# Routed feed-forward stage: pad-row writes shared between two DMA queues, and the vector engine's per-tile bank loads and scatter indices rescheduled

A Trainium2 kernel in raw Bass, reviewed for correctness before it was run.

## The reference

~~~python
import numpy as np
import jax
import jax.numpy as jnp
def _softmax(x, axis=-1):
    return jax.nn.softmax(x, axis=axis)
def _gelu(x):
    return jax.nn.gelu(x, approximate=True)
def _silu(x):
    return jax.nn.silu(x)
def _sigmoid(x):
    return jax.nn.sigmoid(x)
def _layernorm(x, axis=-1, eps=1e-05):
    m = jnp.mean(x, axis=axis, keepdims=True)
    v = jnp.var(x, axis=axis, keepdims=True)
    return (x - m) / jnp.sqrt(v + eps)
def _scatter_add(tgt, idx, src, axis=0):
    return tgt.at[idx].add(src)
def _segment_sum(src, seg, n):
    return jax.ops.segment_sum(src, seg, n)
kernel_name = 'mk_seq_postln_d1_jaxref_r8_235fc1'
def setup_inputs(seed: int=0):
    np.random.seed(seed)
    _w = jnp.asarray
    def _L0_attn_setup():
        import jax, jax.numpy as jnp
        import numpy as np
        B, N, D, H = (4, 256, 128, 8)
        HD = D // H
        TEMPER = 1.0
        LN_EPS = 1e-05
        def _leaky(x):
            return jnp.where(x > 0, x, 0.01 * x)
        key = jax.random.key(seed)
        ks = jax.random.split(key, 6)
        return {'h': jax.random.normal(ks[0], (B, N, D), dtype=jnp.float32), 'Wl': jax.random.normal(ks[1], (D, D), dtype=jnp.float32) * D ** (-0.5), 'Wr': jax.random.normal(ks[2], (D, D), dtype=jnp.float32) * D ** (-0.5), 'att_l': jax.random.normal(ks[3], (1, HD), dtype=jnp.float32) * HD ** (-0.5), 'att_r': jax.random.normal(ks[4], (1, HD), dtype=jnp.float32) * HD ** (-0.5), 'Wf': jax.random.normal(ks[5], (D, D), dtype=jnp.float32) * D ** (-0.5), 'ln_gamma': jnp.ones((D,), dtype=jnp.float32), 'ln_beta': jnp.zeros((D,), dtype=jnp.float32)}
    _L0_attn_in = _L0_attn_setup()
    def _L0_ffn_setup():
        import jax, jax.numpy as jnp
        import numpy as np
        D_MODEL = 128
        D_HIDDEN = 512
        NUM_BANKS = 16
        NUM_SELECTED = 2
        key = jax.random.key(seed)
        ks = jax.random.split(key, 7)
        s = 0.02
        return {'tensor': jax.random.normal(ks[0], (4, 128, D_MODEL), dtype=jnp.float32), 'Wr': jax.random.normal(ks[1], (D_MODEL, NUM_BANKS), dtype=jnp.float32) * s, 'br': jnp.zeros((NUM_BANKS,), dtype=jnp.float32), 'W1': jax.random.normal(ks[2], (NUM_BANKS, D_MODEL, D_HIDDEN), dtype=jnp.float32) * s, 'b1': jnp.zeros((NUM_BANKS, D_HIDDEN), dtype=jnp.float32), 'W2': jax.random.normal(ks[3], (NUM_BANKS, D_HIDDEN, D_MODEL), dtype=jnp.float32) * s, 'b2': jnp.zeros((NUM_BANKS, D_MODEL), dtype=jnp.float32)}
    _L0_ffn_in = _L0_ffn_setup()
    _d = {'L0_attn_h': _L0_attn_in['h'], 'L0_attn_Wl': _L0_attn_in['Wl'], 'L0_attn_Wr': _L0_attn_in['Wr'], 'L0_attn_att_l': _L0_attn_in['att_l'], 'L0_attn_att_r': _L0_attn_in['att_r'], 'L0_attn_Wf': _L0_attn_in['Wf'], 'L0_attn_ln_gamma': _L0_attn_in['ln_gamma'], 'L0_attn_ln_beta': _L0_attn_in['ln_beta'], 'L0_ffn_Wr': _L0_ffn_in['Wr'], 'L0_ffn_br': _L0_ffn_in['br'], 'L0_ffn_W1': _L0_ffn_in['W1'], 'L0_ffn_b1': _L0_ffn_in['b1'], 'L0_ffn_W2': _L0_ffn_in['W2'], 'L0_ffn_b2': _L0_ffn_in['b2']}
    _x0 = _d['L0_attn_h']
    _d['L0_attn_h'] = jax.random.normal(jax.random.fold_in(jax.random.key(seed), 1), (8, 256, 128), dtype=_x0.dtype)
    del _x0
    return _d
def reference(L0_attn_h, L0_attn_Wl, L0_attn_Wr, L0_attn_att_l, L0_attn_att_r, L0_attn_Wf, L0_attn_ln_gamma, L0_attn_ln_beta, L0_ffn_Wr, L0_ffn_br, L0_ffn_W1, L0_ffn_b1, L0_ffn_W2, L0_ffn_b2):
    def _L0_attn_ref(h, Wl, Wr, att_l, att_r, Wf, ln_gamma, ln_beta):
        import jax, jax.numpy as jnp
        import numpy as np
        B, N, D, H = (4, 256, 128, 8)
        HD = D // H
        TEMPER = 1.0
        LN_EPS = 1e-05
        def _leaky(x):
            return jnp.where(x > 0, x, 0.01 * x)
        b, n, d = h.shape
        fl = (h @ Wl.T).reshape(b, n, H, HD).transpose(0, 2, 1, 3)
        fr = (h @ Wr.T).reshape(b, n, H, HD).transpose(0, 2, 1, 3)
        sl = jnp.einsum('bhnd,d->bhn', _leaky(fl), att_l[0])
        sr = jnp.einsum('bhnd,d->bhn', _leaky(fr), att_r[0])
        score = (sl[:, :, :, None] + sr[:, :, None, :]) / TEMPER
        p = jax.nn.softmax(score, axis=-1)
        ctx = jnp.einsum('bhnm,bhmd->bhnd', p, fr)
        h_sa = ctx.transpose(0, 2, 1, 3).reshape(b, n, d)
        fh = h_sa @ Wf.T
        y = h + fh
        mu = jnp.mean(y, axis=-1, keepdims=True)
        var = jnp.mean(jnp.square(y - mu), axis=-1, keepdims=True)
        return (y - mu) * jax.lax.rsqrt(var + LN_EPS) * ln_gamma + ln_beta
    def _L0_ffn_ref(tensor, Wr, br, W1, b1, W2, b2):
        import jax, jax.numpy as jnp
        import numpy as np
        D_MODEL = 128
        D_HIDDEN = 512
        NUM_BANKS = 16
        NUM_SELECTED = 2
        logits = jnp.einsum('bsd,de->bse', tensor, Wr) + br
        probs = jax.nn.softmax(logits, axis=-1)
        topv, topi = jax.lax.top_k(probs, NUM_SELECTED)
        gate = jnp.sum(jax.nn.one_hot(topi, NUM_BANKS, dtype=tensor.dtype) * topv[..., None], axis=-2)
        h = jax.nn.relu(jnp.einsum('bsd,edh->bseh', tensor, W1) + b1)
        y = jnp.einsum('bseh,ehm->bsem', h, W2) + b2
        out = jnp.einsum('bse,bsem->bsm', gate, y)
        return out
    x = L0_attn_h
    x = _layernorm(x + _L0_attn_ref(x, L0_attn_Wl, L0_attn_Wr, L0_attn_att_l, L0_attn_att_r, L0_attn_Wf, L0_attn_ln_gamma, L0_attn_ln_beta), axis=-1)
    x = _layernorm(x + _L0_ffn_ref(x, L0_ffn_Wr, L0_ffn_br, L0_ffn_W1, L0_ffn_b1, L0_ffn_W2, L0_ffn_b2), axis=-1)
    return x
_drawn_inputs = setup_inputs
def setup_inputs(seed=0):
    import zlib
    import numpy as np
    out = dict(_drawn_inputs(seed))
    spreads = {'L0_attn_ln_gamma': (1.0, 0.2),
     'L0_attn_ln_beta': (0.0, 0.1),
     'L0_ffn_br': (0.0, 0.619),
     'L0_ffn_b1': (0.0, 0.8),
     'L0_ffn_b2': (0.0, 0.625)}
    factors = {'L0_attn_Wl': 8.0,
     'L0_attn_att_l': 8.0,
     'L0_ffn_Wr': 3.81,
     'L0_ffn_W1': 7.143,
     'L0_ffn_W2': 5.526}
    for name, (base, spread) in spreads.items():
        noise = np.random.default_rng([zlib.crc32(name.encode()), seed]).standard_normal(out[name].shape)
        drawn = base * np.exp(spread * noise) if base else spread * noise
        out[name] = jnp.asarray(drawn.astype(out[name].dtype))
    for name, factor in factors.items():
        out[name] = (out[name] * factor).astype(out[name].dtype)
    return out
~~~

## The kernel before

This version passed the check below.

Parts that the change does not touch are left out, as marked.

~~~python
import numpy as np
import concourse.bass as bass
from concourse import mybir
from contextlib import ExitStack
P = 128
B, N, D = 8, 256, 128
H, HD = 8, 16
E, F = 16, 512
TOK = B * N
NT = TOK // P
NCH = 4
TC = NT // NCH
CW = TC * P
FC = F // P
K2 = 2
Q = (TOK * K2 + E * (P - 1)) // P
LN_EPS = 1e-5
REGION = TOK + P
REG_T = REGION // P
XROWS = E * REGION + P
W = D + 3
DEPTH = 4
YROWS = K2 * TOK + Q * P
def columns(widths):
    at, out = 0, {}
    for name, w in widths:
        out[name] = (at, at + w)
        at += w
    return out, at
PCOLS0, PW0 = columns([("wr_t", D), ("wl_t", D), ("att_r", 1), ("att_l", 1)])
PCOLS, PW = columns([("wf_t", D), ("gamma", D), ("beta", D), ("gate_w", E), ("gate_b", E), ("b1_t", E * FC)])
CCOLS0, CWID0 = columns([("same_head", D), ("head_of", H), ("head_first", H)])
CCOLS, CWID = columns([("ident", P), ("before", P), ("token", NT), ("iota_e", E), ("dump", Q), ("pad_row", 3),
                       ("region", E), ("bank_before", E * E), ("tile_floor", E * E), ("tile", 1), ("start", E),
                       ("minus_half", TC)])
def shape_constants():
# ... lines 37 to 49 left out
    put("dump", P * np.arange(Q)[None])
    put("pad_row", np.concatenate([K2 * TOK + p, np.full_like(p, -1), np.ones_like(p)], axis=1))
    put("region", REGION * e[None])
    put("bank_before", (e[None, :] < e[:, None]).reshape(1, -1))
    put("tile_floor", np.broadcast_to(P * e[None, :], (E, E)).reshape(1, -1))
# ... lines 55 to 58 left out
def routed_block(nc, h, h_t, first_params, params, first_consts, consts, w1, w2, b2, out, x_rows, y_rows):
    f32, bf16, f16 = mybir.dt.float32, mybir.dt.bfloat16, mybir.dt.float16
    i32, u32 = mybir.dt.int32, mybir.dt.uint32
    ALU, ACT, AX = mybir.AluOpType, mybir.ActivationFunctionType, mybir.AxisListType.X
    ctx = ExitStack()
    with ctx:
        def sb(name, shape, dt=f32):
            return ctx.enter_context(nc.sbuf_tensor(name, shape, dt))
        def sem(name):
            return ctx.enter_context(nc.semaphore(name))
# ... lines 69 to 73 left out
        h_sb = sb("h_sb", [P, NT, D])
        ht_sb = sb("ht_sb", [D, TOK])
        w1_sb = sb("w1_sb", [D, E * F])
        w2_sb = sb("w2_sb", [P, E * F])
# ... lines 78 to 121 left out
        slot = sb("slot", [P, NT * K2], i32)
        pads_at = sb("pads_at", [1, E], i32)
        pad_rows = sb("pad_rows", [P, W])
        ntl = sb("ntl", [P, E])
        cmp = sb("cmp", [P, E * E])
# ... lines 127 to 133 left out
        tile_row = sb("tile_row", [1, Q], i32)
        bank = sb("bank", [1, Q + DEPTH], i32)
        dst = sb("dst", [P, Q], i32)
        xg = sb("xg", [P, DEPTH, W])
        xt = sb("xt", [D, 2, P])
        yo = sb("yo", [P, DEPTH, D])
        first = sb("first", [P, 1])
        sent = sb("sent", [P, 1])
# ... lines 142 to 145 left out
        bk = [ctx.enter_context(nc.psum_tensor(f"bank{i}", [P, 512], f32)) for i in range(8)]
# ... lines 147 to 155 left out
        ones_ready, blocks_ready, before_ready = sem("ones_ready"), sem("blocks_ready"), sem("before_ready")
        hbeta_ready, tags_ready = sem("hbeta_ready"), sem("tags_ready")
        dve_link, pool_link, tag_link = sem("dve_link"), sem("pool_link"), sem("tag_link")
        fr_ready, fl_ready = sem("fr_ready"), sem("fl_ready")
        low_r_ready, pos_l_ready = sem("low_r_ready"), sem("pos_l_ready")
        leaky_r_ready, leaky_l_ready = sem("leaky_r_ready"), sem("leaky_l_ready")
        sr_ready, negmax_ready, col_ready, csumd_ready = (
            sem("sr_ready"), sem("negmax_ready"), sem("col_ready"), sem("csumd_ready"))
        sl_ready, g_ready, g_copied = sem("sl_ready"), sem("g_ready"), sem("g_copied")
        d1_ready, row_ready = sem("d1_ready"), sem("row_ready")
        scale_ready, scale_t_ready, scale_t_copied = sem("scale_ready"), sem("scale_t_ready"), sem("scale_t_copied")
        fh_ready, y_ready = sem("fh_ready"), sem("y_ready")
        mv_ready = [sem(f"mv_ready{n}") for n in range(3)]
        rstd_ready = [sem(f"rstd_ready{n}") for n in range(3)]
        yn_ready, z_ready, x1_ready = sem("yn_ready"), sem("z_ready"), sem("x1_ready")
        x1t_ready, x1t_copied = sem("x1t_ready"), sem("x1t_copied")
        lg_ready, both_ready, rank_ready, rank_read = (
            sem("lg_ready"), sem("both_ready"), sem("rank_ready"), sem("rank_read"))
        exin_ready, exo_ready = sem("exin_ready"), sem("exo_ready")
        slot_ready, dispatched, pads_at_ready, pads_ready, pads_out = (
            sem("slot_ready"), sem("dispatched"), sem("pads_at_ready"), sem("pads_ready"), sem("pads_out"))
        row_bank_ready, tiles_turned, tiles_ready = sem("row_bank_ready"), sem("tiles_turned"), sem("tiles_ready")
        x_in = [sem(f"x_in{k}") for k in range(DEPTH)]
        scattered = [sem(f"scattered{k}") for k in range(DEPTH)]
        xt_done, xt_copied, dst_ready = sem("xt_done"), sem("xt_copied"), sem("dst_ready")
        w1_ready, up_low, up_high = sem("w1_ready"), sem("up_low"), sem("up_high")
        relu_dve, relu_act = sem("relu_dve"), sem("relu_act")
        down_done, yo_ready = sem("down_done"), sem("yo_ready")
        y_in = [sem(f"y_in{j}") for j in range(NCH)]
        y1_scaled, y1_added, res_ready, out_done = sem("y1_scaled"), sem("y1_added"), sem("res_ready"), sem("out_done")
        block = ctx.enter_context(nc.Block())
        h_v = h.rearrange("b (p u) d -> p b (u d)", u=2)
        out_v = out.rearrange("b (p u) d -> p b (u d)", u=2)
        yb_v = y_rows[0:TOK, :].rearrange("(b p u) d -> p b (u d)", p=P, u=2)
        ya_v = y_rows[TOK:2 * TOK, :].rearrange("(b p u) d -> p b (u d)", p=P, u=2)
        def by_batch(t, j):
            return t[:, TC * j:TC * (j + 1), :].rearrange("p (b u) d -> p b (u d)", u=2)
        def tiles(j):
            return slice(TC * j, TC * (j + 1))
        def by_tile(a):
            return a[:, :].rearrange("p (t d) -> p t d", t=TC)
        def loop(engine, step):
            full = Q // DEPTH
            for k in range(DEPTH):
                step(k, k, 0)
            with engine.Fori(1, full) as i:
                for k in range(DEPTH):
                    step(DEPTH * i + k, k, i)
            for q in range(DEPTH * full, Q):
                step(q, q % DEPTH, full)
        def known(q):
            return isinstance(q, int)
        def wave(stages):
            for r in range(NCH + len(stages) - 1):
                for k in reversed(range(len(stages))):
                    if stages[k] is not None and 0 <= r - k < NCH:
                        stages[k](r - k)
        @block.sync
        def _(sp):
            sp.dma_start(par0[:, :], first_params[:, :]).then_inc(par0_in, 16)
            for j in range(NCH):
                sp.dma_start(ht_sb[:, j * CW:(j + 1) * CW], h_t[:, j * CW:(j + 1) * CW]).then_inc(ht_in[j], 16)
            for j in range(NCH):
                sp.dma_start(by_batch(h_sb, j), h_v[:, 2 * j:2 * j + 2, :]).then_inc(h_in[j], 16)
            for e in range(0, E, 4):
                sp.dma_start(w1_sb[:, e * F:(e + 4) * F], w1[:, e * F:(e + 4) * F]).then_inc(w_in, 16)
                sp.dma_start(w2_sb[:, e * F:(e + 4) * F], w2[:, e * F:(e + 4) * F]).then_inc(w_in, 16)
            sp.dma_start(b2_sb[:, :], b2.partition_broadcast(P)).then_inc(b2_in, 16)
            sp.wait_ge(pads_ready, 1)
            sp.dma_start(x_rows[E * REGION:E * REGION + P, :], pad_rows[:, :]).then_inc(pads_out, 16)
            sp.wait_ge(pads_at_ready, 1)
            for e in range(E):
                at = sp.value_load(pads_at[0:1, e:e + 1], min_val=e * REGION, max_val=e * REGION + TOK)
                sp.dma_start(x_rows[bass.ds(at, P), :], pad_rows[:, :]).then_inc(pads_out, 16)
            sp.wait_ge(tiles_ready, 1)
            sp.wait_ge(dispatched, 16 * NT * K2)
            sp.wait_ge(pads_out, 16 * (E + 1))
            def fetch(q, k, i):
                at = sp.value_load(tile_row[0:1, bass.ds(q, 1)], min_val=0, max_val=E * REGION)
                if not known(q) or q >= DEPTH:
                    sp.wait_ge(xt_done, q - DEPTH + 1)
                    sp.wait_ge(dst_ready, q - DEPTH + 1)
                sp.dma_start(xg[:, k, :], x_rows[bass.ds(at, P), :]).then_inc(x_in[k], 16)
            loop(sp, fetch)
            for k in range(DEPTH):
                sp.wait_ge(scattered[k], 16 * len(range(k, Q, DEPTH)))
            for j in range(NCH):
                sp.dma_start(by_batch(ya, j), ya_v[:, 2 * j:2 * j + 2, :]).then_inc(y_in[j], 16)
                sp.dma_start(by_batch(yb, j), yb_v[:, 2 * j:2 * j + 2, :]).then_inc(y_in[j], 16)
            for j in range(NCH):
                sp.wait_ge(res_ready, j + 1)
                sp.dma_start(out_v[:, 2 * j:2 * j + 2, :], by_batch(res, j)).then_inc(out_done, 16)
            sp.wait_ge(out_done, 16 * NCH)
        @block.scalar
        def _(act):
            act.dma_start(con0[:, :], first_consts[:, :]).then_inc(con0_in, 16)
            act.dma_start(con[:, :], consts[:, :]).then_inc(con_in, 16)
            act.dma_start(par[:, :], params[:, :]).then_inc(par_in, 16)
            def project(j):
                s = j % 2
                act.wait_ge(fr_ready, j + 1)
                if j >= 2:
                    act.wait_ge(sr_ready, j - 1)
                nc.scalar.activation(leaky_r[:, s, :], ps_fr[s][:, :], ACT.Copy, scale=0.01).then_inc(low_r_ready, 1)
                act.wait_ge(fl_ready, j + 1)
                if j >= 2:
                    act.wait_ge(sl_ready, j - 1)
                nc.scalar.activation(neg_l[:, s, :], ps_fl[:, :], ACT.Relu, scale=-0.01)
                nc.scalar.activation(leaky_l[:, s, :], ps_fl[:, :], ACT.Relu).then_inc(pos_l_ready, 1)
            def attend(j):
                s = j % 2
                act.wait_ge(negmax_ready, j + 1)
                if j >= 2:
                    act.wait_ge(csumd_ready, j - 1)
                for b in range(2):
                    nc.scalar.activation(col[:, s, b * N:(b + 1) * N], ps_sr[:, b * N:(b + 1) * N], ACT.Exp,
                                         bias=stat[:, j, b:b + 1],
                                         accum_out=stat[:, j, 2 + b:3 + b]).then_inc(col_ready, 1)
            def weigh(j):
                s = j % 2
                act.wait_ge(g_ready, j + 1)
                if j >= 2:
                    act.wait_ge(fh_ready, j - 1)
                nc.scalar.activation(g_sb[:, s, :, :].rearrange("h b d -> h (b d)"), ps_g[0:H, 0:2 * D],
                                     ACT.Copy).then_inc(g_copied, 1)
                act.wait_ge(d1_ready, j + 1)
                nc.scalar.activation(row[:, :], d1[:, :], ACT.Exp).then_inc(row_ready, 1)
            def mix(j):
                act.wait_ge(scale_t_ready, j + 1)
                nc.scalar.activation(scale_t[:, j % 2, :], ps_mix[0:H, :], ACT.Copy).then_inc(scale_t_copied, 1)
            def normalise(n, dst_, x, j, done):
                act.wait_ge(rstd_ready[n], j + 1)
                for t in range(TC):
                    ins = nc.scalar.activation(dst_[:, TC * j + t, :], x[:, TC * j + t, :], ACT.Identity,
                                               scale=rstd[:, n, j, t:t + 1], bias=shift[:, n, j, t:t + 1])
                ins.then_inc(done, 1)
            def norm1(j):
                normalise(0, x1, x1, j, yn_ready)
            def norm2(j):
                normalise(1, x1, x1, j, x1_ready)
            def logits(j):
                act.wait_ge(x1t_ready, j + 1)
                nc.scalar.activation(x1t[:, j % 2, :], ps_rt[:, :], ACT.Copy).then_inc(x1t_copied, 1)
                act.wait_ge(exin_ready, j + 1)
                nc.scalar.activation(exo[:, tiles(j), :], exin[:, tiles(j), :], ACT.Exp).then_inc(exo_ready, 1)
            wave([project, attend, weigh, mix, norm1, norm2, logits, None])
            held = [act.alloc_register(f"act_bank{k}") for k in range(2)]
            def load_w1(q, k):
                act.reg_load(held[k % 2], bank[0:1, bass.ds(q, 1)])
                e = act.snap(held[k % 2], min_val=0, max_val=E - 1)
                nc.scalar.activation(w1_now[:, k % 2, :], w1_sb[:, bass.ds(e * F, F)], ACT.Copy).then_inc(w1_ready, 1)
            def relu_high(q, k):
                e = act.snap(held[k % 2], min_val=0, max_val=E - 1)
                act.wait_ge(up_high, q + 1)
                if not known(q) or q >= 2:
                    act.wait_ge(down_done, q - 1)
                for c in range(FC // 2, FC):
                    ins = nc.scalar.activation(hid[:, k % 2, c, :],
                                               ps_h[k % 2][1][:, (c % 2) * P:(c % 2 + 1) * P], ACT.Relu,
                                               bias=views["b1_t"][:, bass.ds(e * FC + c, 1)])
                ins.then_inc(relu_act, 1)
            act.wait_ge(w_in, 16 * E // 2)
            act.wait_ge(tiles_ready, 1)
            load_w1(0, 0)
            def step(q, k, i):
                if not known(q) or q + 1 < Q:
                    load_w1(q + 1, k + 1)
                relu_high(q, k)
            loop(act, step)
            for j in range(NCH):
                act.wait_ge(y_in[j], 32)
                for t in range(TC * j, TC * (j + 1)):
                    ins = nc.scalar.activation(ya[:, t, :], ya[:, t, :], ACT.Copy, scale=g12[:, t, 0:1])
                ins.then_inc(y1_scaled, 1)
                if j:
                    normalise(2, res, ya, j - 1, res_ready)
            normalise(2, res, ya, NCH - 1, res_ready)
        @block.gpsimd
        def _(pool):
            links = [0]
            def link(ins):
                links[0] += 1
                ins.then_inc(pool_link, 1)
                pool.wait_ge(pool_link, links[0])
            nc.gpsimd.memset(ones[:, :], 1.0)
            nc.gpsimd.memset(ones_bf[:, :], 1.0).then_inc(ones_ready, 1)
            nc.gpsimd.memset(pad_rows[:, 0:D], 0.0)
            nc.gpsimd.memset(x1_rows[:, :, D + 2:D + 3], 0.0)
            pool.wait_ge(con_in, 16)
            nc.gpsimd.tensor_copy(pad_rows[:, D:W], views["pad_row"]).then_inc(pads_ready, 1)
            nc.gpsimd.tensor_copy(x1_rows[:, :, D:D + 1], views["token"].unsqueeze(2)).then_inc(tags_ready, 1)
            def rsqrt(n, j):
                pool.wait_ge(mv_ready[n], j + 1)
                nc.gpsimd.tensor_scalar(shift[:, n, j, :], mv[:, n, j, :, 0], -1.0, None, ALU.mult)
                link(nc.gpsimd.tensor_scalar(ve[:, n, j, :], mv[:, n, j, :, 1], LN_EPS, None, ALU.add))
                link(nc.gpsimd.tensor_tensor(rstd[:, n, j, :], ve[:, n, j, :], views["minus_half"], ALU.pow))
                nc.gpsimd.tensor_tensor(shift[:, n, j, :], shift[:, n, j, :], rstd[:, n, j, :],
                                        ALU.mult).then_inc(rstd_ready[n], 1)
            def project(j):
                s = j % 2
                pool.wait_ge(pos_l_ready, j + 1)
                nc.gpsimd.tensor_tensor(leaky_l[:, s, :], leaky_l[:, s, :], neg_l[:, s, :],
                                        ALU.subtract).then_inc(leaky_l_ready, 1)
                if j == 0:
                    pool.wait_ge(par_in, 16)
                    pool.wait_ge(con_in, 16)
                pool.wait_ge(h_in[j], 16)
                nc.gpsimd.tensor_tensor(h_beta[:, tiles(j), :], h_sb[:, tiles(j), :],
                                        views["beta"].unsqueeze(1).to_broadcast([P, TC, D]),
                                        ALU.add).then_inc(hbeta_ready, 1)
            def mix(j):
                rsqrt(0, j)
            def norm1(j):
                pool.wait_ge(yn_ready, j + 1)
                link(nc.gpsimd.tensor_tensor(x1[:, tiles(j), :], x1[:, tiles(j), :],
                                             views["gamma"].unsqueeze(1).to_broadcast([P, TC, D]), ALU.mult))
                pool.wait_ge(hbeta_ready, j + 1)
                nc.gpsimd.tensor_tensor(x1[:, tiles(j), :], x1[:, tiles(j), :], h_beta[:, tiles(j), :],
# ... lines 374 to 376 left out
            def dispatch(j):
# ... lines 378 to 380 left out
                for t in range(TC * j, TC * (j + 1)):
                    for c in range(K2):
                        nc.gpsimd.indirect_dma_start(
                            x_rows[:, :], bass.IndirectOffsetOnAxis(ap=slot[:, K2 * t + c:K2 * t + c + 1], axis=0),
                            x1_rows[:, t, :], None).then_inc(dispatched, 16)
            wave([project, None, None, mix, norm1, norm2, None, dispatch])
            for q in range(Q):
                pool.wait_ge(yo_ready, q + 1)
                nc.gpsimd.indirect_dma_start(y_rows[:, :], bass.IndirectOffsetOnAxis(ap=dst[:, q:q + 1], axis=0),
                                             yo[:, q % DEPTH, :], None).then_inc(scattered[q % DEPTH], 16)
            for j in range(NCH):
                pool.wait_ge(y1_scaled, j + 1)
# ... lines 393 to 398 left out
        def _(dve):
# ... lines 400 to 469 left out
            def logits(j):
                T = tiles(j)
                if j == 0:
                    dve.wait_ge(par_in, 16)
                dve.wait_ge(lg_ready, j + 1)
                link(nc.vector.tensor_tensor(lg[:, T, :], ps_lg.rearrange("p (t e) -> p t e", t=TC),
                                             views["gate_b"].unsqueeze(1).to_broadcast([P, TC, E]), ALU.add))
                for t in range(TC * j, TC * (j + 1)):
                    ins = nc.vector.max(top[:, t, :], lg[:, t, :])
                link(ins)
                for t in range(TC * j, TC * (j + 1)):
                    ins = nc.vector.max_index(topi[:, t, :], top[:, t, :], lg[:, t, :])
                link(ins)
                link(nc.vector.tensor_tensor(
                    pick[:, T, :, :], views["iota_e"].unsqueeze(1).unsqueeze(1).to_broadcast([P, TC, K2, E]),
                    topi[:, T, 0:K2].unsqueeze(3).to_broadcast([P, TC, K2, E]), ALU.is_equal))
                nc.vector.tensor_tensor(both[:, T, :], pick[:, T, 0, :], pick[:, T, 1, :],
                                        ALU.add).then_inc(both_ready, 1)
                nc.vector.tensor_tensor(exin[:, T, 0:E], lg[:, T, :], top[:, T, 0:1].to_broadcast([P, TC, E]),
                                        ALU.subtract)
                nc.vector.tensor_tensor(exin[:, T, E:E + 1], top[:, T, 1:2], top[:, T, 0:1],
                                        ALU.subtract).then_inc(exin_ready, 1)
                nc.vector.tensor_copy(x1_rows[:, T, D + 1:D + 2], topi[:, T, 0:1])
                dve.wait_ge(rank_ready, j + 1)
                nc.vector.tensor_tensor(
                    rsel[:, :, :, :], pick[:, T, :, :],
                    ps_rank[:, 0:TC * E].rearrange("p (t e) -> p t e", t=TC).unsqueeze(2)
                    .to_broadcast([P, TC, K2, E]), ALU.mult).then_inc(rank_read, 1)
                if j == NCH - 1:
                    nc.vector.tensor_tensor(pads_at[:, :], ps_count[0:1, :], views["region"][0:1, :],
                                            ALU.add).then_inc(pads_at_ready, 1)
                    link(nc.vector.tensor_tensor(by_bank(cmp), by_bank(views["tile_floor"]),
                                                 ps_count.unsqueeze(2).to_broadcast([P, E, E]), ALU.is_lt))
            def by_bank(a):
                return a[:, :].rearrange("p (e k) -> p e k", e=E)
            def place(j):
                T = tiles(j)
                T2 = slice(TC * K2 * j, TC * K2 * (j + 1))
                dve.wait_ge(rank_read, j + 1)
                ranks = rankf[:, j % 2, :]
                link(nc.vector.tensor_reduce(ranks, rsel[:, :, :, :].rearrange("p t k e -> p (t k) e"), AX, ALU.add))
                nc.vector.scalar_tensor_tensor(slot[:, T2].rearrange("p (t k) -> p t k", k=K2), topi[:, T, 0:K2],
                                               float(REGION), ranks.rearrange("p (t k) -> p t k", k=K2),
                                               ALU.mult, ALU.add).then_inc(slot_ready, 1)
                dve.wait_ge(exo_ready, j + 1)
                link(nc.vector.tensor_reduce(esum[:, T], exo[:, T, 0:E], AX, ALU.add))
                link(nc.vector.reciprocal(g12[:, T, 0], esum[:, T]))
                link(nc.vector.tensor_tensor(g12[:, T, 1], exo[:, T, E], g12[:, T, 0], ALU.mult))
            wave([project, attend, weigh, mix, None, norm2, logits, place])
            link(nc.vector.tensor_reduce(ntl[:, :], by_bank(cmp), AX, ALU.add))
            link(nc.vector.tensor_tensor(by_bank(cmp), by_bank(views["bank_before"]),
                                         ntl[:, :].unsqueeze(1).to_broadcast([P, E, E]), ALU.mult))
            link(nc.vector.tensor_reduce(off[:, :], by_bank(cmp), AX, ALU.add))
            nc.vector.tensor_scalar(start[:, :], off[:, :], -1.0, None, ALU.mult)
            link(nc.vector.tensor_tensor(endt[:, :], off[:, :], ntl[:, :], ALU.add))
            nc.vector.tensor_tensor(start[:, :], start[:, :], views["start"], ALU.add)
            link(nc.vector.tensor_scalar(past[:, :], endt[:, :], views["tile"], None, ALU.is_le))
            link(nc.vector.scalar_tensor_tensor(within[:, :], off[:, :], views["tile"], past[:, :], ALU.is_le,
                                                ALU.subtract))
            nc.vector.scalar_tensor_tensor(junk_e[:, 0, :], start[:, :], 1.0, within[:, :], ALU.mult, ALU.mult,
                                           accum_out=row_bank[:, 0:1])
            nc.vector.scalar_tensor_tensor(junk_e[:, 1, :], views["iota_e"], 1.0, within[:, :], ALU.mult, ALU.mult,
                                           accum_out=row_bank[:, 1:2]).then_inc(row_bank_ready, 1)
            dve.wait_ge(tiles_turned, 1)
            nc.vector.tensor_scalar(tile_row[:, :], ps_tiles[0:1, 0:Q], float(E * REG_T), float(P), ALU.add, ALU.mult)
            nc.vector.tensor_copy(bank[:, 0:Q], ps_tiles[0:1, Q:2 * Q]).then_inc(tiles_ready, 1)
            held = [dve.alloc_register(f"dve_bank{k}") for k in range(DEPTH)]
            def copy_xt(q, k):
                dve.wait_ge(xt_done, q + 1)
                nc.vector.tensor_copy(xt[:, k % 2, :], ps_x[k % 2][:, 0:P]).then_inc(xt_copied, 1)
            def index(q, k):
                dve.reg_load(held[k % DEPTH], bank[0:1, bass.ds(q, 1)])
                e = dve.snap(held[k % DEPTH], min_val=0, max_val=E - 1)
                tag = xg[:, k % DEPTH, :]
                if not known(q) or q:
                    dve.wait_ge(dst_ready, q)
                nc.vector.tensor_scalar(first[:, :], tag[:, D + 1:D + 2], views["iota_e"][:, bass.ds(e, 1)],
                                        float(TOK), ALU.is_equal, ALU.mult)
                link_in_loop(nc.vector.scalar_tensor_tensor(sent[:, :], tag[:, D + 2:D + 3],
                                                            views["dump"][:, bass.ds(q, 1)],
                                                            tag[:, D:D + 1], ALU.mult, ALU.add), q)
                nc.vector.tensor_tensor(dst[:, bass.ds(q, 1)], first[:, :], sent[:, :], ALU.add).then_inc(dst_ready, 1)
            def link_in_loop(ins, q):
                ins.then_inc(tag_link, 1)
                dve.wait_ge(tag_link, q + 1)
            def relu_low(q, k):
                e = dve.snap(held[k % DEPTH], min_val=0, max_val=E - 1)
                dve.wait_ge(up_low, q + 1)
                for c in range(FC // 2):
                    ins = nc.vector.tensor_scalar(hid[:, k % 2, c, :], ps_h[k % 2][0][:, c * P:(c + 1) * P],
                                                  views["b1_t"][:, bass.ds(e * FC + c, 1)], 0.0, ALU.add, ALU.max)
                ins.then_inc(relu_dve, 1)
            def copy_y(q, k, i):
                e = dve.snap(held[k], min_val=0, max_val=E - 1)
                dve.wait_ge(down_done, q + 1)
                if not known(q) or q >= DEPTH:
                    dve.wait_ge(scattered[k], 16 * i)
                nc.vector.tensor_tensor(yo[:, k, :], ps_y[k % 2][:, 0:D], b2_sb[:, bass.ds(e * D, D)],
                                        ALU.add).then_inc(yo_ready, 1)
            dve.wait_ge(b2_in, 16)
            for q in range(2):
                copy_xt(q, q)
                index(q, q)
            relu_low(0, 0)
            def step(q, k, i):
                if not known(q) or q + 2 < Q:
                    copy_xt(q + 2, k + 2)
                    index(q + 2, k + 2)
                if not known(q) or q + 1 < Q:
                    relu_low(q + 1, k + 1)
                copy_y(q, k, i)
            loop(dve, step)
            for j in range(NCH):
                dve.wait_ge(y_in[j], 32)
                dve.wait_ge(y1_added, j + 1)
                for t in range(TC * j, TC * (j + 1)):
                    ins = nc.vector.scalar_tensor_tensor(ya[:, t, :], yb[:, t, :], g12[:, t, 1:2], ya[:, t, :],
                                                         ALU.mult, ALU.add)
                link(ins)
                moments(2, ya, j)
        @block.tensor
        def _(pe):
            ident = views["ident"]
            def project(j):
                s = j % 2
                if j == 0:
                    pe.wait_ge(par0_in, 16)
                pe.wait_ge(ht_in[j], 16)
                rows = ht_sb[:, j * CW:(j + 1) * CW]
                if j >= 2:
                    pe.wait_ge(csumd_ready, j - 1)
                nc.tensor.matmul(ps_fr[s][:, :], views["wr_t"], rows, start=True, stop=True).then_inc(fr_ready, 1)
                if j:
                    pe.wait_ge(pos_l_ready, j)
                nc.tensor.matmul(ps_fl[:, :], views["wl_t"], rows, start=True, stop=True).then_inc(fl_ready, 1)
            def attend(j):
                if j == 0:
                    pe.wait_ge(blocks_ready, 1)
                else:
                    pe.wait_ge(col_ready, 2 * j)
                pe.wait_ge(leaky_r_ready, j + 1)
                nc.tensor.matmul(ps_sr[:, :], att_r_blk[:, :], leaky_r[:, j % 2, :], start=True,
                                 stop=True).then_inc(sr_ready, 1)
            def weigh(j):
                s = j % 2
                if j == 0:
                    pe.wait_ge(ones_ready, 1)
                    pe.wait_ge(par_in, 16)
                else:
                    pe.wait_ge(d1_ready, j)
                    pe.wait_ge(g_copied, j)
                pe.wait_ge(leaky_l_ready, j + 1)
                for t in range(TC):
                    nc.tensor.matmul(ps_sl[:, H * t:H * (t + 1)], leaky_l[:, s, t * P:(t + 1) * P],
                                     att_l_blk[:, :], start=True, stop=True)
                pe.wait_ge(csumd_ready, j + 1)
                nc.tensor.matmul(ps_stat, ones[:, :], statd[:, s, :, :].rearrange("p k h -> p (k h)"), start=True,
                                 stop=True).then_inc(sl_ready, 1)
                for b in range(2):
                    ins = nc.tensor.matmul(ps_g[0:H, b * D:(b + 1) * D], csumd[:, s, b, :], views["wf_t"],
                                           start=True, stop=True)
                ins.then_inc(g_ready, 1)
            def mix(j):
                s = j % 2
                if j == 0:
                    pe.wait_ge(con_in, 16)
                else:
                    pe.wait_ge(y_ready, j)
                pe.wait_ge(scale_ready, j + 1)
                for t in range(TC):
                    ins = nc.tensor.transpose(ps_mix[0:H, t * P:(t + 1) * P], scale[:, s, t, :], ident)
                ins.then_inc(scale_t_ready, 1)
                pe.wait_ge(g_copied, j + 1)
                pe.wait_ge(scale_t_copied, j + 1)
                for t in range(TC):
                    ins = nc.tensor.matmul(ps_mix[:, t * P:(t + 1) * P], scale_t[:, s, t * P:(t + 1) * P],
                                           g_sb[:, s, t // 2, :], start=True, stop=True)
                ins.then_inc(fh_ready, 1)
            def logits(j):
                if j:
                    pe.wait_ge(rank_read, j)
                pe.wait_ge(x1_ready, j + 1)
# ... lines 652 to 676 left out
            ins.then_inc(tiles_turned, 1)
            held = [pe.alloc_register(f"pe_bank{k}") for k in range(2)]
            def turn_x(q, k, i):
                pe.wait_ge(x_in[k % DEPTH], 16 * (i + 1))
                nc.tensor.transpose(ps_x[k % 2][:, 0:P], xg[:, k % DEPTH, 0:D], ident).then_inc(xt_done, 1)
            def up(q, k):
                pe.wait_ge(xt_copied, q + 1)
# ... lines 684 to 691 left out
            def down(q, k):
                e = pe.snap(held[k % 2], min_val=0, max_val=E - 1)
                pe.wait_ge(relu_dve, q + 1)
                for c in range(FC):
                    if c == FC // 2:
                        pe.wait_ge(relu_act, q + 1)
                    ins = nc.tensor.matmul(ps_y[k % 2][:, 0:D], hid[:, k % 2, c, :],
                                           w2_sb[:, bass.ds(e * F + c * P, P)], start=c == 0, stop=c == FC - 1)
                ins.then_inc(down_done, 1)
            pe.wait_ge(w_in, 16 * E // 2)
# ... lines 702 to 705 left out
            def step(q, k, i):
                if not known(q) or q + 2 < Q:
                    turn_x(q + 2, k + 2, i + (k + 2) // DEPTH)
                if not known(q) or q + 1 < Q:
                    up(q + 1, k + 1)
                pe.reg_load(held[k % 2], bank[0:1, bass.ds(q, 1)])
                down(q, k)
            loop(pe, step)
def kernel(L0_attn_h, L0_attn_Wl, L0_attn_Wr, L0_attn_att_l, L0_attn_att_r, L0_attn_Wf, L0_attn_ln_gamma,
# ... lines 715 to 724 left out
    ins = {
        "h": h,
        "h_t": h.reshape(B, P, 2, D).transpose(3, 0, 2, 1).reshape(D, TOK),
        "first_params": np.concatenate([wr.T, wl.T, np.tile(att_r.reshape(-1), H)[:, None],
                                        np.tile(att_l.reshape(-1), H)[:, None]], axis=1),
# ... lines 730 to 739 left out
    aps = [nc.dram_tensor(k, v.shape, mybir.dt.from_np(v.dtype), kind="ExternalInput").ap() for k, v in ins.items()]
    out = nc.dram_tensor("out", (B, N, D), mybir.dt.float32, kind="ExternalOutput").ap()
    x_rows = nc.dram_tensor("x_rows", (XROWS, W), mybir.dt.float32, kind="Internal").ap()
    y_rows = nc.dram_tensor("y_rows", (YROWS, D), mybir.dt.float32, kind="Internal").ap()
    routed_block(nc, *aps, out, x_rows, y_rows)
    r = run_bass_kernel_spmd(nc, [ins], core_ids=[0])
    return r.results[0]["out"]
~~~

## The change

The sixteen per-bank pad writes into `x_rows` are divided between the sync and scalar queues, even banks on one and odd banks on the other, so that issuing them takes less time before the first tile is fetched. In the tile loop the vector engine loads each bank number into a register ahead of use through `hold_bank`. The scatter-index arithmetic moves behind the copies and the relu that feed the tensor engine, so the matmul path no longer waits behind it.

~~~diff
--- before.py
+++ after.py
@@ -223,9 +223,9 @@
             sp.dma_start(b2_sb[:, :], b2.partition_broadcast(P)).then_inc(b2_in, 16)
             sp.wait_ge(pads_ready, 1)
             sp.dma_start(x_rows[E * REGION:E * REGION + P, :], pad_rows[:, :]).then_inc(pads_out, 16)
             sp.wait_ge(pads_at_ready, 1)
-            for e in range(E):
+            for e in range(0, E, 2):
                 at = sp.value_load(pads_at[0:1, e:e + 1], min_val=e * REGION, max_val=e * REGION + TOK)
                 sp.dma_start(x_rows[bass.ds(at, P), :], pad_rows[:, :]).then_inc(pads_out, 16)
             sp.wait_ge(tiles_ready, 1)
             sp.wait_ge(dispatched, 16 * NT * K2)
@@ -298,8 +298,13 @@
                 nc.scalar.activation(x1t[:, j % 2, :], ps_rt[:, :], ACT.Copy).then_inc(x1t_copied, 1)
                 act.wait_ge(exin_ready, j + 1)
                 nc.scalar.activation(exo[:, tiles(j), :], exin[:, tiles(j), :], ACT.Exp).then_inc(exo_ready, 1)
             wave([project, attend, weigh, mix, norm1, norm2, logits, None])
+            act.wait_ge(pads_ready, 1)
+            act.wait_ge(pads_at_ready, 1)
+            for e in range(1, E, 2):
+                at = act.value_load(pads_at[0:1, e:e + 1], min_val=e * REGION, max_val=e * REGION + TOK)
+                act.dma_start(x_rows[bass.ds(at, P), :], pad_rows[:, :]).then_inc(pads_out, 16)
             held = [act.alloc_register(f"act_bank{k}") for k in range(2)]
             def load_w1(q, k):
                 act.reg_load(held[k % 2], bank[0:1, bass.ds(q, 1)])
                 e = act.snap(held[k % 2], min_val=0, max_val=E - 1)
@@ -537,9 +542,8 @@
             def copy_xt(q, k):
                 dve.wait_ge(xt_done, q + 1)
                 nc.vector.tensor_copy(xt[:, k % 2, :], ps_x[k % 2][:, 0:P]).then_inc(xt_copied, 1)
             def index(q, k):
-                dve.reg_load(held[k % DEPTH], bank[0:1, bass.ds(q, 1)])
                 e = dve.snap(held[k % DEPTH], min_val=0, max_val=E - 1)
                 tag = xg[:, k % DEPTH, :]
                 if not known(q) or q:
                     dve.wait_ge(dst_ready, q)
@@ -551,8 +555,10 @@
                 nc.vector.tensor_tensor(dst[:, bass.ds(q, 1)], first[:, :], sent[:, :], ALU.add).then_inc(dst_ready, 1)
             def link_in_loop(ins, q):
                 ins.then_inc(tag_link, 1)
                 dve.wait_ge(tag_link, q + 1)
+            def hold_bank(q, k):
+                dve.reg_load(held[k % DEPTH], bank[0:1, bass.ds(q, 1)])
             def relu_low(q, k):
                 e = dve.snap(held[k % DEPTH], min_val=0, max_val=E - 1)
                 dve.wait_ge(up_low, q + 1)
                 for c in range(FC // 2):
@@ -566,18 +572,22 @@
                     dve.wait_ge(scattered[k], 16 * i)
                 nc.vector.tensor_tensor(yo[:, k, :], ps_y[k % 2][:, 0:D], b2_sb[:, bass.ds(e * D, D)],
                                         ALU.add).then_inc(yo_ready, 1)
             dve.wait_ge(b2_in, 16)
-            for q in range(2):
-                copy_xt(q, q)
-                index(q, q)
+            hold_bank(0, 0)
+            hold_bank(1, 1)
+            copy_xt(0, 0)
+            copy_xt(1, 1)
             relu_low(0, 0)
+            index(0, 0)
             def step(q, k, i):
                 if not known(q) or q + 2 < Q:
                     copy_xt(q + 2, k + 2)
-                    index(q + 2, k + 2)
                 if not known(q) or q + 1 < Q:
                     relu_low(q + 1, k + 1)
+                    index(q + 1, k + 1)
+                if not known(q) or q + 2 < Q:
+                    hold_bank(q + 2, k + 2)
                 copy_y(q, k, i)
             loop(dve, step)
             for j in range(NCH):
                 dve.wait_ge(y_in[j], 32)
~~~

## The check

The check is the build for the chip, then a run in the instruction-level simulator with its race detector on. The run must end, and the outputs must be finite and agree with the reference within bounds. The ways it can end:

A. it passes
B. a data race: two accesses to the same memory (SBUF, PSUM or DRAM) that nothing orders, a PSUM bank conflict among them
C. a semaphore race: a wait that different increments can meet, or an increment or clear that is not ordered with a wait and can change what the wait sees
D. deadlock or hang: instructions wait on each other for ever, whether the build finds the cycle, the simulator stops, or the run times out
E. NaN or inf turns up in an output or on the way
F. wrong values: finite, but they differ from the reference by more than the check allows
G. a read of memory that was never written or still holds another tile's data, or an access out of bounds
H. the build refuses the kernel: no space, an operand or instruction that the hardware rules do not allow, or a check of the builder such as low-precision accumulation
I. the chip stops the program with an error

## The review, before the run

**Pad writes, count.** SP issues one fixed DMA plus e = 0, 2, …, 14, which is 9. ACT issues e = 1, 3, …, 15, which is 8. The 17 × 16 = 272 increments equal `sp.wait_ge(pads_out, 16 * (E + 1))`. Only the full total meets that wait, so two queues sharing the semaphore is sound.

**Pad writes, data.** ACT waits for `pads_ready` (for `pad_rows`) and for `pads_at_ready` (for `pads_at`) before its `value_load`. Destinations start between `e * REGION` and `e * REGION + TOK` and span P rows. Each therefore stays in its own region, and begins after the rows that dispatch fills. Fetches wait for everything.

**Deadlock through ACT.** `pads_at_ready` comes from the vector engine's `logits(3)`. That needs `rank_ready` and nothing that ACT does after its wave. Safe.

**Counts in the tile loop (Q = 47).**
- `copy_xt`: 0 and 1, then q+2 for q = 0..44, which is 47.
- `index`: 0, then q+1 for q = 0..45, which is 47. `dst_ready` and `tag_link` still advance one per tile, in order.
- `relu_low` and `hold_bank` also cover 0..46.

**Register rotation.** At step q the live registers are q, q+1 and q+2, out of four. `hold_bank(4, 4)` in step 2 overwrites `held[0]`, last used by `copy_y(0)` in step 0. Every user takes a fresh `snap`. Safe.

**`xg` reuse.** `fetch(q)` waits for `dst_ready >= q - 3`, which is `index(q-4)`. The vector engine in step q needs `xt_done >= q + 3`, hence `fetch(q+2)`, hence `index(q-2)`, which ran in step q-3. No cycle, and tags are read before the slot is refilled.

**`xt` reuse.** `copy_xt(q+2)` waits for the transpose that PE issues after `up(q)`. Unchanged.

**`dst` against the scatter.** `index(q)` precedes `copy_y(q)` on the vector engine, and Pool waits for `yo_ready >= q + 1`. Safe.

**`first` and `sent`.** They are guarded by `dve.wait_ge(dst_ready, q)` and `link_in_loop`, as before.

**`bank`, least trusted.** The writer is the vector engine: `nc.vector.tensor_copy(bank[:, 0:Q], ps_tiles[0:1, Q:2 * Q]).then_inc(tiles_ready, 1)`. The next instructions on that engine are now `dve.wait_ge(b2_in, 16)`, `hold_bank(0, 0)` and `hold_bank(1, 1)`. The last two run `dve.reg_load(..., bank[0:1, bass.ds(q, 1)])`.

`b2_in` belongs to a weight DMA that SP issues near the start of the kernel. It says nothing about `tiles_ready` and has very likely arrived already. No `dve.wait_ge(tiles_ready, 1)` exists on this path.

Before the change, `copy_xt(0, 0)` came first and waited for `xt_done >= 1`. That implies PE's transpose, the fetch into `xg`, and SP's own `sp.wait_ge(tiles_ready, 1)`. The load in `index` was thus ordered behind the copy by a long chain. The first two loads now precede that chain; later ones follow a `copy_xt` and are covered.

Being on the same engine does not close the gap. The Trainium skill, "VectorE: DVE Perf Modes", classes register operations as handled by the sequencer alone, and reports that the per-op drain does not make a same-engine read-after-write safe without a semaphore. "PSUM — Partial Sum Buffer" adds that the sequencer waits only for dispatch of earlier engine work, not for its completion. The kernel agrees elsewhere: ACT waits for `tiles_ready` before `load_w1(0, 0)`, and `link` guards dependent vector operations.

The loads of `bank[0]` and `bank[1]` therefore race with the write of 47 words that include them. Stale values would select wrong bias columns and `b2` rows for tiles 0 and 1, or give an index outside 0..15. The race detector should report the pair first.

**Build.** ACT gains eight value loads and dynamic DMAs of the form SP already uses. Small risk.

Chances: A 9%, B 77%, C 4%, D 1%, E 1%, F 2%, G 4%, H 2%, I 0%.

Forecast: B

## The result

The version read memory that it had not written, or went out of bounds.

~~~text
RuntimeError: Attempt to read data for sbuf tensor bank (id: 71) accessed memory that's uninitialized
~~~

## The repair

A later version passed the same check. Against the failing version:

~~~diff
--- before.py
+++ after.py
@@ -567,18 +567,19 @@
                 ins.then_inc(relu_dve, 1)
             def copy_y(q, k, i):
                 e = dve.snap(held[k], min_val=0, max_val=E - 1)
                 dve.wait_ge(down_done, q + 1)
                 if not known(q) or q >= DEPTH:
                     dve.wait_ge(scattered[k], 16 * i)
                 nc.vector.tensor_tensor(yo[:, k, :], ps_y[k % 2][:, 0:D], b2_sb[:, bass.ds(e * D, D)],
                                         ALU.add).then_inc(yo_ready, 1)
             dve.wait_ge(b2_in, 16)
+            dve.wait_ge(tiles_ready, 1)
             hold_bank(0, 0)
             hold_bank(1, 1)
             copy_xt(0, 0)
             copy_xt(1, 1)
             relu_low(0, 0)
             index(0, 0)
             def step(q, k, i):
                 if not known(q) or q + 2 < Q:
                     copy_xt(q + 2, k + 2)
~~~

## Why

The fault is in the new prologue of the vector engine's tile loop. The engine writes the bank numbers with

`nc.vector.tensor_copy(bank[:, 0:Q], ps_tiles[0:1, Q:2 * Q]).then_inc(tiles_ready, 1)`

The next lines that do work on that engine are `dve.wait_ge(b2_in, 16)`, `hold_bank(0, 0)` and `hold_bank(1, 1)`. Each `hold_bank` is `dve.reg_load(held[k % DEPTH], bank[0:1, bass.ds(q, 1)])`, so they read `bank[0]` and `bank[1]`.

The only wait between the copy and the loads is on `b2_in`. That semaphore belongs to the `b2` DMA which SP starts before its pad writes and tells nothing about `bank`. A register load need not wait for the datapath's earlier work, so it can read `bank` before the copy has stored anything. In the lines shown, nothing else writes `bank`. The load therefore meets bytes that were never written, and the tool stops with "sbuf tensor bank (id: 71) accessed memory that's uninitialized".

Before the change, each `reg_load` stood in `index`, after `copy_xt`. `copy_xt(0, 0)` waits for `xt_done`, which needs PE's transpose. That needs SP's fetch, which stands behind `sp.wait_ge(tiles_ready, 1)`. The loads were ordered through three engines without a wait of their own. Moving the first two ahead of `copy_xt` took that order away. The `hold_bank(q + 2, k + 2)` calls inside `step` still follow a `copy_xt` and were not exposed.

The repair adds one line, `dve.wait_ge(tiles_ready, 1)`, before `hold_bank(0, 0)`. The increment hangs on the copy that writes `bank`, so passing the wait means that the copy has completed. This cures the order and does not merely silence the check. It cannot block for good: the copy is earlier on the same engine and needs nothing that follows the wait. All later `hold_bank` calls come after it too.

The one-line repair passed. So the pad writes moved to ACT, the later place of `index` and the four-register rotation have nothing to do with the failure; they are unchanged in the passing version.

The message does not say which load tripped it. `hold_bank(0, 0)` comes first in program order, but that is reading, not tool text. Whether the race detector would also have reported the pair, had the run gone on, is not settled.

## On a chip

Probably yes, not run on a chip: the Trainium skill, "VectorE: DVE Perf Modes", says that VectorE's drain does not make a same-engine read-after-write safe without a semaphore, and lists register operations as handled by the sequencer alone. By the code, a leftover value in `held[0]` or `held[1]` could pick wrong `b1_t`, `iota_e` and `b2_sb` columns for tiles 0 and 1, or an index outside those tensors.

## The review in hindsight

The review named the cause exactly: `hold_bank(0, 0)` and `hold_bank(1, 1)` run before anything orders them behind the copy into `bank`, and `b2_in` does not cover it. It even noted that no `dve.wait_ge(tiles_ready, 1)` exists on this path, which is the line the repair adds. It chose letter B, and the result is G.

The step that went wrong is "The race detector should report the pair first". It did not ask what `bank` held when the load ran. "Stale values would select wrong bias columns" may still hold on a chip. In the lines shown, the copy is the only writer of `bank`. A load that runs ahead of that one write finds memory that was never written, and the simulator refuses such a read when it happens. Asking for an earlier writer of `bank[0]` would have given a reason to move weight from B to G, which was given 4%.

The closings of the pad counts, register rotation, `xg` reuse and `dst` order fit the repaired version, which passed with all of them unchanged.

## What to carry to other kernels

When a register load is moved earlier, list every wait it used to stand behind and check which of them carried the ordering for the memory it reads. A producer on the same engine is not ordered before a register load by program order; wait on the semaphore that the producing instruction increments. If the unordered write is the buffer's first, the simulator may report an uninitialised read, as here, rather than a race.
